# A change to a kernel

A Trainium2 kernel in raw Bass. Each change is traced through the code before it is run; then its result is given, and at the end why.

## The inputs

From the reference program:

~~~python
kernel_name = 'mk_xattn_ffn_d1_seqx_r4_36ae3f'
~~~

The reference program's inputs, by name, type and shape:

~~~text
x: float32 [4, 512, 512]
ctx_512: float32 [4, 512, 128]
L0_xattn_W0: float32 [8, 128, 64]
L0_xattn_a_self0: float32 [8, 64]
L0_xattn_a_neigh0: float32 [8, 64]
L0_xattn_b0: float32 [8, 64]
L0_xattn_W1: float32 [8, 512, 64]
L0_xattn_a_self1: float32 [8, 64]
L0_xattn_a_neigh1: float32 [8, 64]
L0_xattn_b1: float32 [8, 64]
L0_ffn_w_gating: float32 [2, 512, 2048]
L0_ffn_w_linear: float32 [2048, 512]
~~~

## The kernel

This version passes the check below. Parts that the changes do not touch are left out, as marked.

~~~python
from contextlib import ExitStack
import concourse.bass as bass
from concourse import mybir
P = 128
F32 = mybir.dt.float32
BF16 = mybir.dt.bfloat16
FP8 = mybir.dt.float8e4
U32 = mybir.dt.uint32
I32 = mybir.dt.int32
RADD = bass.bass_isa.ReduceOp.add
RMAX = bass.bass_isa.ReduceOp.max
ALU = mybir.AluOpType
ACT = mybir.ActivationFunctionType
AX = mybir.AxisListType
LRELU_ALPHA = 0.2
MASK_VAL = -1e10
LN_EPS = 1e-5
# ... lines 18 to 23 left out
    def add(self, k=1):
        self.n += k
        return self.base + self.n
def dense_program(nc, T):
    x, ctx_in, out = T["x"], T["ctx"], T["out"]
    B, N, D = x.shape
    FI = ctx_in.shape[2]
    H, _, O = T["W0"].shape
    HID = T["wg"].shape[2]
    NT = N // P
    KD = D // P
    HB = HID // P
    assert H * O == D and FI == P and N == 512 and D == 512
    with ExitStack() as st:
        def sb(name, shape, dt=F32):
            return st.enter_context(nc.sbuf_tensor("d_" + name, shape, dt))
        def ps(name, shape, dt=F32):
            return st.enter_context(nc.psum_tensor("d_" + name, shape, dt))
        def sem(name):
            return st.enter_context(nc.semaphore("d_" + name))
        ident = sb("ident", [P, P])
        ident_b = sb("ident_b", [P, P], BF16)
        ones8 = sb("ones8", [H, P])
        W = [sb("W0", [P, 1, D]), sb("W1", [P, KD, D])]
# ... lines 48 to 50 left out
        w_gating = sb("w_gating", [P, 2 * KD, HID], BF16)
        w_linear = sb("w_linear", [P, HB, D], BF16)
        x_t = sb("x_t", [P, NT, D])
        ctx_t = sb("ctx_t", [P, NT, FI])
# ... lines 55 to 76 left out
        gate16 = sb("gate16", [P, N], BF16)
        gelu16 = sb("gelu16", [P, N], BF16)
        up16 = sb("up16", [P, N], BF16)
        act16 = sb("act16", [P, N], BF16)
        acts = sb("acts", [P, HB, N], BF16)
# ... lines 82 to 120 left out
        gate16_ready = sem("gate16_ready")
        gelu_ready = sem("gelu_ready")
        acts_ready = sem("acts_ready")
        fvec = sem("fvec")
        down_ready = sem("down_ready")
        out_ready = sem("out_ready")
        STAGES = 2 * KD + HB // KD
        stage = work[:, :, :].rearrange("p a b -> p (a b)")
# ... lines 129 to 265 left out
        def _(dve):
# ... lines 267 to 277 left out
                    def step(ins):
                        ins.then_inc(vec, 1)
                        dve.wait_ge(vec, count.add())
# ... lines 281 to 285 left out
            with dve.Fori(0, B) as b:
                count = Count(b * VEC_N + 3 * STAGES)
                def step(ins):
                    ins.then_inc(vec, 1)
                    dve.wait_ge(vec, count.add())
                def spacer():
                    V.memset(stat[:, 7:8], 0.0)
                def moments(src, n):
                    for t in range(NT):
                        last = V.bn_stats(bn6[:, t, :], src[:, t, :])
                    step(last)
                    spacer()
                    for t in range(NT):
                        last = V.bn_aggr(mv[:, t, :], bn6[:, t, :])
                    step(last)
                    V.tensor_scalar(std[:, :], mv[:, :, 1], LN_EPS, None, ALU.add).then_inc(var_ready, 1)
                    dve.wait_ge(std_ready, b * 2 + n)
                    step(V.reciprocal(rstd[:, :], std[:, :]))
# ... lines 304 to 311 left out
                for l in range(2):
# ... lines 313 to 323 left out
                    V.tensor_copy(attn_nT[:, :], ps_bc[0:H, :]).then_inc(vec, 1)
                    attn_nT_written = count.add()
                    with dve.Fori(0, H) as h:
                        j = b * (2 * H) + h + l * H
                        hcount = Count(j * HVEC_N)
                        def hstep(ins):
                            ins.then_inc(hvec, 1)
                            dve.wait_ge(hvec, hcount.add())
                        dve.wait_ge(vec, attn_nT_written)
                        V.tensor_scalar(attn_nT1[:, :], attn_nT[:, :], ident[0:H, bass.ds(h, 1)], None,
                                        ALU.mult).then_inc(row_picked, 1)
                        dve.wait_ge(row_spread, j + 1)
                        for t in range(NT):
# ... lines 337 to 342 left out
                            V.tensor_scalar(stat[:, 0:1], stat[:, 2:3], -1.0, None, ALU.mult).then_inc(max_ready, 1)
# ... lines 344 to 350 left out
                    for t in range(NT):
                        last = V.tensor_tensor(gat[:, t, :], gat[:, t, :], bias[:, l, :], ALU.add)
# ... lines 353 to 355 left out
                    last = V.scalar_tensor_tensor(out=gat[:, :, :], in0=work[:, :, :], scalar=-1.0, in1=gat[:, :, :],
                                                  op0=ALU.add, op1=ALU.max)
                    if l == 0:
                        last.then_inc(hidden_ready, 1)
# ... lines 360 to 365 left out
                for t in range(NT):
                    last = V.tensor_scalar(xq8[:, t, :], x_t[:, t, :], mv[:, t, 0:1], rstd[:, t:t + 1],
# ... lines 368 to 371 left out
                with dve.Fori(0, HB) as hb:
                    f = b * HB + hb
                    fcount = Count(f * FVEC_N)
                    def fstep(ins):
                        ins.then_inc(fvec, 1)
                        dve.wait_ge(fvec, fcount.add())
                    dve.wait_ge(gate_ready, b * HB + hb + 1)
                    V.tensor_copy(gate16[:, :], ps_big[:, 0, :]).then_inc(gate16_ready, 1)
                    fstep(V.tensor_copy(up16[:, :], ps_big[:, 1, :]))
                    dve.wait_ge(gelu_ready, f + 1)
                    fstep(V.tensor_tensor(act16[:, :], gelu16[:, :], up16[:, :], ALU.mult))
                    quantise(acts[:, bass.ds(hb, 1), :], act16[:, :], e1[:, :], e2[:, :], fstep).then_inc(acts_ready, 1)
                    fstep(V.tensor_copy(stat[:, 5:6], mv[:, 0, 0:1]))
                    assert fcount.n == FVEC_N
                dve.wait_ge(down_ready, b + 1)
                dve.wait_ge(stored, b * 16)
                for t in range(NT):
                    step(V.tensor_copy(y16[:, :], ps_big[:, t, :]))
                    ins = V.tensor_tensor(out_t[:, t, :], x_t[:, t, :], y16[:, :], ALU.add)
                    if t < NT - 1:
                        step(ins)
                ins.then_inc(out_ready, 1)
                assert count.n == VEC_N
def fast_program(nc, T, bad_flag):
    x, ctx_in, out = T["x"], T["ctx"], T["out"]
    B, N, D = x.shape
    FI = ctx_in.shape[2]
    H, _, O = T["W0"].shape
    HID = T["wg"].shape[2]
    NT, KD, HB = N // P, D // P, HID // P
# ... lines 402 to 407 stand in the diff
        def sem(name):
            return st.enter_context(nc.semaphore("f_" + name))
        ident = sb("ident", [P, P])
        ident_b = sb("ident_b", [P, P], BF16)
        ones = sb("ones", [P, 1])
        x_t = sb("x_t", [P, B * NT, D])
        top8 = sb("top8", [P, B * NT, 8])
# ... lines 415 to 421 stand in the diff
        bias0 = sb("bias0", [P, KD])
        bias1 = sb("bias1", [P, D])
        h_T = sb("h_T", [P, 2, KD, N])
# ... lines 425 to 430 stand in the diff
        std0 = sb("std0", [P, B * NT])
        bn1 = sb("bn1", [P, B * NT, 6])
        mv1 = sb("mv1", [P, B * NT, 2])
        var1 = sb("var1", [P, B * NT])
        std1 = sb("std1", [P, B * NT])
        rstd1 = sb("rstd1", [P, B * NT])
        xq8 = sb("xq8", [P, NT, D], FP8)
# ... lines 438 to 458 stand in the diff
        row = sb("row", [P, 4, B * NT])
# ... lines 460 to 470 stand in the diff
        bias_loaded = sem("bias_loaded")
        late_loaded = sem("late_loaded")
        stage_loaded = [sem(f"stage_loaded{i}") for i in range(RING)]
        consts_zero = sem("consts_zero")
        ident_ready = sem("ident_ready")
        vec = sem("vec")
        src1_ready = sem("src1_ready")
# ... lines 478 to 485 stand in the diff
        std0_ready = sem("std0_ready")
        var_ready = sem("var_ready")
# ... lines 488 to 542 stand in the diff
                    ins = sp.dma_start(stage[:, i % RING, :].rearrange("p (k n) -> p k n", k=KD), wl_dram[i - 2 * KD])
                ins.then_inc(stage_loaded[i % RING], 16)
            for l in range(2):
                for s, name in enumerate(("as", "an")):
                    sp.dma_start(a_vec[:, s, l, :],
# ... lines 548 to 554 stand in the diff
        def _(pool):
            G = nc.gpsimd
            G.memset(ones[:, :], 1.0).then_inc(consts_zero, 1)
            G.memset(ident[:, :], 0.0).then_inc(consts_zero, 1)
            pool.wait_ge(consts_zero, 2)
            G.affine_select(out=ident[:, :], in_=ident[:, :], compare_op=ALU.not_equal, fill=1.0,
# ... lines 561 to 592 stand in the diff
                    pool.wait_ge(prod_used, s)
# ... lines 594 to 635 stand in the diff
                            mm = pe.matmul(dst[:, :], h_T[:, b % 2, k, t * P:(t + 1) * P], W1[:, k, :],
                                           start=(k == 0), stop=(k == KD - 1))
                        mm.then_inc(ready, 1)
                elif kind == "X":
                    pe.wait_ge(xqb_ready, b + 1)
                    for k in range(KD):
                        dst, ready = take((step, k))
                        for t in range(NT):
                            mm = pe.transpose(dst[:, :].bitcast(BF16)[:, t * P:(t + 1) * P],
# ... lines 645 to 713 stand in the diff
                    act.wait_ge(var0_ready, 1)
                    S.activation(std0[:, :], var0[:, :], ACT.Sqrt).then_inc(std0_ready, 1)
                act.wait_ge(var_ready, b + 1)
                S.activation(std1[:, b * NT:(b + 1) * NT], var1[:, b * NT:(b + 1) * NT], ACT.Sqrt).then_inc(std_ready, 1)
            def widen(b):
# ... lines 719 to 725 stand in the diff
                    for k in range(KD):
                        exp_part((step, k), bias0[:, k:k + 1])
# ... lines 728 to 751 stand in the diff
            count = Count(0)
            done = {}
            def did(name, ins):
                ins.then_inc(vec, 1)
                done[name] = count.add()
            def after(*names):
                dve.wait_ge(vec, max(done[n] for n in names))
# ... lines 759 to 781 stand in the diff
                        tile = (f"D{b}", s)
                        n = ELU[tile]
                        dve.wait_ge(exp_ready, n + 1)
# ... lines 785 to 802 stand in the diff
                        did(("min", n), V.tensor_scalar(e[:, n % DE, :], e[:, n % DE, :], 1.0, -1.0, ALU.min, ALU.add))
                    if 2 <= s < NT + 2:
# ... lines 805 to 821 stand in the diff
                    ins = V.bn_aggr(mv1[:, t, :], bn1[:, t, :])
                step(ins)
                V.tensor_scalar(var1[:, b * NT:(b + 1) * NT], mv1[:, b * NT:(b + 1) * NT, 1], LN_EPS, None,
                                ALU.add).then_inc(var_ready, 1)
            def normalise(b):
                dve.wait_ge(std_ready, b + 1)
                step(V.reciprocal(rstd1[:, b * NT:(b + 1) * NT], std1[:, b * NT:(b + 1) * NT]))
                if b:
                    dve.wait_ge(xqb_ready, b)
                for t in range(NT):
                    i = b * NT + t
                    ins = V.tensor_scalar(xq8[:, t, :], x_t[:, i, :], mv1[:, i, 0:1], rstd1[:, i:i + 1],
# ... lines 834 to 864 stand in the diff
                dve.wait_ge(bounds_reduced, 3)
                dve.wait_ge(std0_ready, 1)
                s = [small[:, 8 * i:8 * i + 1] for i in range(8)]
                step(V.tensor_reduce(small[:, 2:4], bound_all[:, :, 0, :], AX.X, ALU.max))
                step(V.tensor_tensor(s[1], small[:, 2:3], small[:, 3:4], ALU.add))
                step(V.tensor_reduce(row[:, 0:1, :].rearrange("p a (s h) -> p (a s) h", s=2),
# ... lines 871 to 877 stand in the diff
                step(V.scalar_tensor_tensor(out=s[6], in0=s[2], scalar=s[4], in1=s[5], op0=ALU.mult, op1=ALU.add))
                step(V.tensor_scalar(s[7], s[6], 2.0 * 1.01, 200.0 + ROUNDING, ALU.mult, ALU.add))
                step(V.reciprocal(row[:, 0, :], std0[:, :]))
                step(V.tensor_tensor(row[:, 1, :], top8[:, :, 0], top8[:, :, 1], ALU.subtract))
                step(V.tensor_tensor(row[:, 1, :], row[:, 1, :], row[:, 0, :], ALU.mult))
                step(V.tensor_tensor(row[:, 2, :], top8[:, :, 0], mv0[:, :, 0], ALU.subtract))
                step(V.tensor_tensor(row[:, 2, :], row[:, 2, :], row[:, 0, :], ALU.mult))
                step(V.tensor_scalar(row[:, 2, :], row[:, 2, :], ROUNDING, s[7], ALU.mult, ALU.add))
                step(V.tensor_scalar(row[:, 1, :], row[:, 1, :], -0.999 * MASK_VAL, None, ALU.mult))
# ... lines 887 to 903 stand in the diff
        bad_flag = st.enter_context(nc.sbuf_tensor("bad_flag", [P, 2], I32))
        fast_program(nc, T, bad_flag)
        redo = nc.values_load(bad_flag[0:1, 0:1], min_val=0, max_val=1)
# ... lines 907 to 915 left out
def kernel(**inputs):
# ... lines 917 to 922 left out
    for short, name in _INS.items():
        a = _np.ascontiguousarray(inputs[name])
        arrays[f"in_{name}_dram"] = a
        T[short] = nc.dram_tensor(f"in_{name}_dram", a.shape, _mybir.dt.from_np(a.dtype), kind="ExternalInput").ap()
    T["out"] = nc.dram_tensor("out_dram", inputs["x"].shape, _mybir.dt.float32, kind="ExternalOutput").ap()
# ... lines 928 to 930 left out
~~~

## The check

Each version is built for the chip and then run in the instruction-level simulator with its race detector on. The run must end, and the outputs must be finite and agree with the reference within bounds. A version can fail by a data race, a semaphore race, a deadlock, NaN or inf, wrong values, a read of memory that it has not written, or a refusal by the build. The simulator fills memory that was never written with NaN and refuses most reads of bytes that still belong to an earlier tile. The race detector takes semaphore waits and drains, with what follows from them, as order. Queue order serves between TensorE's matmuls and transposes, except in the row-tile case below; on another engine it does not order a compute instruction's write after an earlier compute instruction's read, whatever the distance. It also counts as data races, when nothing orders them, two engines on one PSUM bank and 32-partition quadrant, reads included; two matmuls from different row tiles of one tiling mode into one bank and quadrant; and two Pool instructions in which different Q7 cores both read or both write the same 16 partitions, the cores being counted from each operand's start partition. A wait on an engine's compute instruction covers its earlier compute instructions. Most reads of SBUF or PSUM bytes last written under another tensor's name are refused, padding included.

## Change 1, to the kernel above

~~~diff
--- before.py
+++ after.py
@@ -402,6 +402,7 @@
     NP = 2 * KD + HB // KD
     RING = 3
     DE = 4
+    BANKS = 4
     with ExitStack() as st:
         def sb(name, shape, dt=F32):
             return st.enter_context(nc.sbuf_tensor("f_" + name, shape, dt))
@@ -415,7 +416,7 @@
         at8 = sb("at8", [P, B * NT, 8], U32)
         src1 = sb("src1", [P, B * NT], U32)
         src2 = sb("src2", [P, B * NT], U32)
-        ctx_g = sb("ctx_g", [P, B * NT, FI])
+        ctx_t = sb("ctx_t", [P, B * NT, FI])
         ctx_T = sb("ctx_T", [P, 2, N])
         W0 = sb("W0", [P, D])
         W1 = sb("W1", [P, KD, D])
@@ -425,6 +426,7 @@
         y = sb("y", [P, DE, N])
         e = sb("e", [P, DE, N])
         g = sb("g", [P, DE, N])
+        g_src = sb("g_src", [P, NT, N])
         bn0 = sb("bn0", [P, B * NT, 6])
         mv0 = sb("mv0", [P, B * NT, 2])
         var0 = sb("var0", [P, B * NT])
@@ -438,21 +440,24 @@
         xqb = sb("xqb", [P, NT, D], BF16)
         x_T = sb("x_T", [P, 2, KD, N], BF16)
         stage = sb("stage", [P, RING, HID])
-        square = sb("square", [P, HID], BF16)
         w_gating = sb("w_gating", [P, 2 * KD, HID], FP8)
         w_linear = sb("w_linear", [P, HB, D], FP8)
-        gelu = sb("gelu", [P, 2, N], BF16)
+        gate16 = sb("gate16", [P, 2, N], BF16)
+        gelu16 = sb("gelu16", [P, 2, N], BF16)
+        up16 = sb("up16", [P, 3, N], BF16)
+        act16 = sb("act16", [P, 2, N], BF16)
         acts = sb("acts", [P, 2, HB, N], FP8)
         a_vec = sb("a_vec", [P, 2, 2, D])
-        prod = sb("prod", [P, 1 + KD, D])
         score_w = sb("score_w", [P, 2, 1 + KD, H])
-        w0_abs = sb("w0_abs", [P, D])
-        ctx_all = prod[:, :, :].rearrange("p a b -> p (a b)")[:, 0:NT * B * FI]
+        spare = stage[:, :, :].rearrange("p a b -> p (a b)")
+        prod = spare[:, 0:(1 + KD) * D].rearrange("p (c d) -> p c d", d=D)
+        w0_abs = spare[:, (1 + KD) * D:(2 + KD) * D]
+        w0_sum = spare[:, (2 + KD) * D:(3 + KD) * D]
+        square = spare[:, (3 + KD) * D:(3 + KD) * D + HID // 2].bitcast(BF16)
         w_sumsq = sb("w_sumsq", [P, NP])
         out_sum = sb("out_sum", [P, B * NT])
         bound = sb("bound", [P, 2 * (1 + KD) * H])
         bound_all = sb("bound_all", [P, 2, 1 + KD, H])
-        w0_sum = sb("w0_sum", [P, D])
         peak = sb("peak", [P, 2])
         peak_all = sb("peak_all", [P, 2])
         small = sb("small", [P, 64])
@@ -460,11 +465,11 @@
         ok = sb("ok", [P, 2 * B * NT + NP])
         ok_min = sb("ok_min", [P, 1])
         bad = sb("bad", [P, 1])
-        gat_ps = [st.enter_context(nc.psum_tensor(f"f_gat{i}", [P, 512], F32)) for i in range(2)]
+        bank_ps = [st.enter_context(nc.psum_tensor(f"f_bank{i}", [P, 512], F32)) for i in range(BANKS)]
         gate_ps = [st.enter_context(nc.psum_tensor(f"f_gate{i}", [P, 512], F32)) for i in range(2)]
         up_ps = [st.enter_context(nc.psum_tensor(f"f_up{i}", [P, 512], F32)) for i in range(2)]
-        down_ps = [st.enter_context(nc.psum_tensor(f"f_down{i}", [P, 512], F32)) for i in range(2)]
-        src_table = nc.dram_tensor("f_src_table", [B * N, 1], U32).ap()
+        src_table = [nc.dram_tensor(f"f_src_table{b}", [N, 1], U32).ap() for b in range(B)]
+        g_table = [nc.dram_tensor(f"f_g_table{b}", [N, D], F32).ap() for b in range(B)]
         x_loaded = [sem(f"x_loaded{b}") for b in range(B)]
         W0_loaded = sem("W0_loaded")
         W1_loaded = sem("W1_loaded")
@@ -478,8 +483,11 @@
         table_written = [sem(f"table_written{b}") for b in range(B)]
         src2_loaded = [sem(f"src2_loaded{b}") for b in range(B)]
         ctx_loaded = [sem(f"ctx_loaded{b}") for b in range(B)]
-        gat_ready = [sem(f"gat_ready{i}") for i in range(2)]
-        gat_free = [sem(f"gat_free{i}") for i in range(2)]
+        g_written = [sem(f"g_written{i}") for i in range(DE)]
+        g_gathered = [sem(f"g_gathered{b}") for b in range(B)]
+        g_used = sem("g_used")
+        filled = [sem(f"filled{i}") for i in range(BANKS)]
+        drained = [sem(f"drained{i}") for i in range(BANKS)]
         exp_ready = sem("exp_ready")
         elu_done = sem("elu_done")
         var0_ready = sem("var0_ready")
@@ -488,55 +496,73 @@
         std_ready = sem("std_ready")
         xq_ready = sem("xq_ready")
         xqb_ready = sem("xqb_ready")
-        w_cast = sem("w_cast")
+        w_cast = {engine: sem(f"w_cast_{engine}") for engine in ("act", "dve", "pool")}
         w_squared = sem("w_squared")
         gate_up_ready = sem("gate_up_ready")
+        gate16_ready = sem("gate16_ready")
         gelu_ready = sem("gelu_ready")
+        up16_ready = sem("up16_ready")
+        act16_ready = sem("act16_ready")
         act_ready = sem("act_ready")
-        down_ready = sem("down_ready")
-        out_ready = sem("out_ready")
         stored = sem("stored")
         prod_ready = sem("prod_ready")
         prod_used = sem("prod_used")
-        ctx_all_loaded = sem("ctx_all_loaded")
         bound_ready = sem("bound_ready")
         bounds_reduced = sem("bounds_reduced")
         bad_ready = sem("bad_ready")
         bad_summed = sem("bad_summed")
         flag_ready = sem("flag_ready")
-        PLAN = ["C0", "C1", "D0", "D1", "E0", "C2", "D2", "E1", "X0", "C3", "D3", "U0", "E2", "X1",
-                "N0", "U1", "E3", "X2", "N1", "U2", "X3", "N2", "U3", "N3"]
-        tiles = [(s, i) for s in PLAN if s[0] in "CDEX" for i in range({"C": 1, "D": KD, "E": NT, "X": KD}[s[0]])]
-        GAT = {tile: (n % 2, n // 2 + 1) for n, tile in enumerate(tiles)}
+        PLAN = ["C0", "D0", "C1", "D1", "E0", "C2", "D2", "E1", "C3", "D3", "E2", "X0", "U0", "E3", "X1",
+                "U1", "N0", "X2", "U2", "N1", "X3", "U3", "N2", "N3"]
+        tiles = [(s, i) for s in PLAN if s[0] != "U" for i in range({"C": 1, "D": KD, "E": NT, "X": KD, "N": NT}[s[0]])]
+        BANK = {tile: (n % BANKS, n // BANKS + 1) for n, tile in enumerate(tiles)}
         ELU_TILES = [t for t in tiles if t[0][0] in "DE"]
         ELU = {tile: n for n, tile in enumerate(ELU_TILES)}
         E_COUNT = {tile: n + 1 for n, tile in enumerate(t for t in tiles if t[0][0] == "E")}
-        ACT_PLAN = ["C0", "C1", "D0", "W", "D1", "W", "E0", "S0", "C2", "D2", "W", "Q0", "E1", "S1", "X0", "C3", "D3",
-                    "W", "Q1", "U0", "E2", "S2", "X1", "Q2", "U1", "E3", "S3", "X2", "Q3", "U2", "X3", "U3"]
-        DVE_PLAN = ["D0", "D1", "E0", "D2", "L0", "E1", "D3", "L1", "U0", "E2", "N0", "L2", "U1", "F0", "E3", "N1", "L3",
-                    "U2", "N2", "G0", "U3", "N3"]
+        ACT_PLAN = ["C0", "D0", "C1", "D1", "E0", "K0", "K1", "C2", "D2", "E1", "K3", "K4", "C3", "D3", "S0", "E2",
+                    "K6", "K7", "Q0", "S1", "X0", "Q1", "U0", "S2", "E3", "X1", "Q2", "U1", "S3", "W0", "W1", "W2", "W3",
+                    "X2", "Q3", "U2", "W4", "W5", "W6", "W7", "X3", "U3", "W8", "W9", "W10", "W11"]
+        DVE_PLAN = [("D0",), ("D1",), ("E0", "A0", "A1", "A2", "A3", "B0"), ("D2",),
+                    ("E1", "A4", "A5", "A6", "A7", "K2", "B1"), ("D3",), ("R0",), ("L0",),
+                    ("E2", "A8", "A9", "A10", "A11", "K5", "B2"), ("R1",), ("L1",), ("U0",), ("R2",), ("L2",),
+                    ("E3", "A12", "A13", "A14", "A15", "B3"), ("U1",), ("N0", "R3"), ("L3",), ("U2",),
+                    ("N1", "F0", "F1", "F2"), ("U3",), ("N2", "G0"), ("N3",)]
+        CASTER = {i: "pool" if i >= 2 * KD else "dve" if i in (2, 5) else "act" for i in range(NP)}
+        E_ORDER = [s for s in PLAN if s[0] == "E"]
+        def wait_cast(engine, i):
+            engine.wait_ge(w_cast[CASTER[i]], sum(CASTER[j] == CASTER[i] for j in range(i + 1)))
+        def cast_into(i):
+            return w_gating[:, i, :] if i < 2 * KD else \
+                w_linear[:, (i - 2 * KD) * KD:(i - 2 * KD + 1) * KD, :].rearrange("p a b -> p (a b)")
         block = st.enter_context(nc.Block())
         @block.sync
         def _(sp):
-            sp.dma_start(x_t[:, 0:NT, :], x[0].rearrange("(t p) d -> p t d", p=P)).then_inc(x_loaded[0], 16)
-            sp.dma_start(x_t[:, NT:2 * NT, :], x[1].rearrange("(t p) d -> p t d", p=P)).then_inc(x_loaded[1], 16)
+            def load_ctx(b):
+                sp.dma_start(ctx_t[:, b * NT:(b + 1) * NT, :],
+                             ctx_in[b].rearrange("(t p) f -> p t f", p=P)).then_inc(ctx_loaded[b], 16)
+            def load_x(b):
+                sp.dma_start(x_t[:, b * NT:(b + 1) * NT, :],
+                             x[b].rearrange("(t p) d -> p t d", p=P)).then_inc(x_loaded[b], 16)
+            load_ctx(0)
             sp.dma_start(W0[:, :].rearrange("p (h o) -> p h o", h=H),
                          T["W0"].rearrange("h f o -> f h o")).then_inc(W0_loaded, 16)
-            for b in range(2, B):
-                sp.dma_start(x_t[:, b * NT:(b + 1) * NT, :],
-                             x[b].rearrange("(t p) d -> p t d", p=P)).then_inc(x_loaded[b], 16)
             sp.dma_start(bias0[:, :], T["b0"].rearrange("h o -> (h o)").rearrange("(k p) -> p k", p=P),
                          allow_slow_non_contiguous=True).then_inc(bias_loaded, 16)
             sp.dma_start(bias1[:, :], T["b1"].rearrange("h o -> (h o)").partition_broadcast(P)).then_inc(bias_loaded, 16)
+            load_ctx(1)
             for k in range(KD):
                 sp.dma_start(W1[:, k, :].rearrange("p (h o) -> p h o", h=H),
                              T["W1"][:, k * P:(k + 1) * P, :].rearrange("h f o -> f h o")).then_inc(W1_loaded, 16)
+            load_x(0)
+            for b in range(2, B):
+                load_ctx(b)
             wg_dram = T["wg"].rearrange("g (k p) n -> (g k) p n", p=P)
             wl_dram = T["wl"].rearrange("(c k p) n -> c p k n", p=P, k=KD)
             for i in range(NP):
                 if i >= RING:
-                    sp.wait_ge(w_cast, i - RING + 1)
-                    sp.wait_ge(w_squared, i - RING + 1)
+                    wait_cast(sp, i - RING)
+                if i in (1, 3, 7):
+                    load_x({1: 1, 3: 2, 7: 3}[i])
                 if i < 2 * KD:
                     ins = sp.dma_start(stage[:, i % RING, :], wg_dram[i])
                 else:
@@ -548,7 +574,8 @@
                                  T[f"{name}{l}"].rearrange("h o -> (h o)").partition_broadcast(P)).then_inc(late_loaded, 16)
             for b in range(B):
                 for t in range(NT):
-                    sp.wait_ge(out_ready, b * NT + t + 1)
+                    bank, n = BANK[(f"N{b}", t)]
+                    sp.wait_ge(drained[bank], n)
                     sp.dma_start(out[b, t * P:(t + 1) * P, :], x_t[:, b * NT + t, :]).then_inc(stored, 16)
             sp.wait_ge(stored, 16 * B * NT)
         @block.gpsimd
@@ -561,32 +588,39 @@
                             base=0, pattern=[[-1, P]], channel_multiplier=1).then_inc(ident_ready, 1)
             pool.wait_ge(ident_ready, 1)
             G.tensor_copy(ident_b[:, :], ident[:, :]).then_inc(ident_ready, 1)
-            ctx_rows = ctx_in.rearrange("b n f -> (b n) f")
+            def write(b):
+                for t in range(NT):
+                    n = E_COUNT[(f"E{b}", t)]
+                    pool.wait_ge(elu_done, n)
+                    i = ELU[(f"E{b}", t)] % DE
+                    pool.dma_start(g_table[b][t * P:(t + 1) * P, :], g[:, i, :]).then_inc(g_written[i], 16)
             def compose(b):
+                pool.wait_ge(src1_ready, b + 1)
+                pool.dma_start(src_table[b].rearrange("(t p) o -> p (t o)", p=P),
+                               src1[:, b * NT:(b + 1) * NT], allow_slow_non_contiguous=True).then_inc(table_written[b], 16)
                 pool.wait_ge(table_written[b], 16)
                 for t in range(b * NT, (b + 1) * NT):
-                    G.indirect_dma_start(src2[:, t:t + 1], None, src_table,
+                    G.indirect_dma_start(src2[:, t:t + 1], None, src_table[b],
                                          bass.IndirectOffsetOnAxis(ap=src1[:, t:t + 1], axis=0)).then_inc(src2_loaded[b], 16)
             def gather(b):
                 pool.wait_ge(src2_loaded[b], 16 * NT)
-                for t in range(b * NT, (b + 1) * NT):
-                    G.indirect_dma_start(ctx_g[:, t, :], None, ctx_rows,
-                                         bass.IndirectOffsetOnAxis(ap=src2[:, t:t + 1], axis=0)).then_inc(ctx_loaded[b], 16)
+                for t in range(NT):
+                    pool.wait_ge(g_written[ELU[(f"E{b}", t)] % DE], 16 * (b + 1))
+                if b:
+                    pool.wait_ge(g_used, b * NT)
+                for t in range(NT):
+                    G.indirect_dma_start(g_src[:, t, :], None, g_table[b],
+                                         bass.IndirectOffsetOnAxis(ap=src2[:, b * NT + t:b * NT + t + 1], axis=0)).then_inc(g_gathered[b], 16)
             def cast(i):
                 pool.wait_ge(stage_loaded[i % RING], 16 * (i // RING + 1))
-                dst = w_gating[:, i, :] if i < 2 * KD else \
-                    w_linear[:, (i - 2 * KD) * KD:(i - 2 * KD + 1) * KD, :].rearrange("p a b -> p (a b)")
-                G.tensor_copy(dst, stage[:, i % RING, :], saturate=False).then_inc(w_cast, 1)
-            compose(0)
-            compose(1)
-            gather(0)
-            gather(1)
-            compose(2)
-            compose(3)
-            gather(2)
-            gather(3)
-            for i in range(NP):
-                cast(i)
+                G.tensor_copy(cast_into(i), stage[:, i % RING, :], saturate=False).then_inc(w_cast["pool"], 1)
+            for b in range(B):
+                if b == B - 1:
+                    for i in range(2 * KD, NP):
+                        cast(i)
+                write(b)
+                compose(b)
+                gather(b)
             pool.wait_ge(late_loaded, 16 * 4)
             for s in range(2):
                 if s:
@@ -594,42 +628,40 @@
                 for c in range(1 + KD):
                     w = W0[:, :] if c == 0 else W1[:, c - 1, :]
                     G.tensor_tensor(prod[:, c, :], w, a_vec[:, s, min(c, 1), :], ALU.mult).then_inc(prod_ready, 1)
-            pool.wait_ge(prod_used, 2)
-            pool.dma_start(ctx_all.rearrange("p (t f) -> p t f", f=FI),
-                           ctx_rows.rearrange("(t p) f -> p t f", p=P)).then_inc(ctx_all_loaded, 16)
             pool.wait_ge(bound_ready, 3)
             G.partition_all_reduce(bound_all[:, :, :, :].rearrange("p s c h -> p (s c h)"), bound[:, :], P, RADD).then_inc(bounds_reduced, 1)
-            G.partition_all_reduce(w0_sum[:, :], w0_abs[:, :], P, RADD).then_inc(bounds_reduced, 1)
+            G.partition_all_reduce(w0_sum, w0_abs, P, RADD).then_inc(bounds_reduced, 1)
             G.partition_all_reduce(peak_all[:, :], peak[:, :], P, RMAX).then_inc(bounds_reduced, 1)
         @block.tensor
         def _(pe):
             def take(tile):
-                bank, n = GAT[tile]
+                bank, n = BANK[tile]
                 if n > 1:
-                    pe.wait_ge(gat_free[bank], n - 1)
-                return gat_ps[bank], gat_ready[bank]
+                    pe.wait_ge(drained[bank], n - 1)
+                return bank_ps[bank], filled[bank]
+            def wait_drained(*of):
+                for tile in of:
+                    bank, n = BANK[tile]
+                    pe.wait_ge(drained[bank], n)
             pe.wait_ge(ident_ready, 2)
             for step in PLAN:
                 kind, b = step[0], int(step[1])
                 if kind == "C":
-                    pe.wait_ge(ctx_loaded[b], 16 * NT)
+                    pe.wait_ge(ctx_loaded[b], 16)
                     dst, ready = take((step, 0))
                     for t in range(NT):
-                        mm = pe.transpose(dst[:, t * P:(t + 1) * P], ctx_g[:, b * NT + t, :], ident[:, :])
+                        mm = pe.transpose(dst[:, t * P:(t + 1) * P], ctx_t[:, b * NT + t, :], ident[:, :])
                     mm.then_inc(ready, 1)
                 elif kind == "D":
                     pe.wait_ge(W0_loaded, 16)
-                    bank, n = GAT[(f"C{b}", 0)]
-                    pe.wait_ge(gat_free[bank], n)
+                    wait_drained((f"C{b}", 0))
                     for k in range(KD):
                         dst, ready = take((step, k))
                         pe.matmul(dst[:, :], W0[:, k * P:(k + 1) * P], ctx_T[:, b % 2, :],
                                   start=True, stop=True).then_inc(ready, 1)
                 elif kind == "E":
                     pe.wait_ge(W1_loaded, 16 * KD)
-                    for k in range(KD - 2, KD):
-                        bank, n = GAT[(f"D{b}", k)]
-                        pe.wait_ge(gat_free[bank], n)
+                    wait_drained(*((f"D{b}", k) for k in range(KD)))
                     for t in range(NT):
                         dst, ready = take((step, t))
                         for k in range(KD):
@@ -645,69 +677,65 @@
                                               xqb[:, t, k * P:(k + 1) * P], ident_b[:, :])
                         mm.then_inc(ready, 1)
                 elif kind == "U":
-                    for k in range(KD - 2, KD):
-                        bank, n = GAT[(f"X{b}", k)]
-                        pe.wait_ge(gat_free[bank], n)
-                    pe.wait_ge(w_cast, 2 * KD)
+                    wait_drained(*((f"X{b}", k) for k in range(KD)))
+                    for i in range(2 * KD):
+                        if b == 0:
+                            wait_cast(pe, i)
                     for hb in range(HB):
                         i = b * HB + hb
                         if i >= 2:
-                            pe.wait_ge(act_ready, i - 1)
+                            pe.wait_ge(gate16_ready, i - 1)
+                            pe.wait_ge(up16_ready, i - 1)
                         for dst, first in ((gate_ps[i % 2], 0), (up_ps[i % 2], KD)):
                             for k in range(KD):
                                 mm = pe.matmul(dst[:, :], w_gating[:, first + k, hb * P:(hb + 1) * P],
                                                x_T[:, b % 2, k, :], start=(k == 0), stop=(k == KD - 1))
                         mm.then_inc(gate_up_ready, 1)
                 else:
-                    pe.wait_ge(w_cast, NP)
+                    wait_cast(pe, NP - 1)
                     pe.wait_ge(act_ready, HB * (b + 1))
                     for t in range(NT):
-                        i = b * NT + t
-                        if i >= 2:
-                            pe.wait_ge(out_ready, i - 1)
+                        dst, ready = take((step, t))
                         for k in range(HB):
-                            mm = pe.matmul(down_ps[i % 2][:, :], acts[:, b % 2, k, t * P:(t + 1) * P], w_linear[:, k, :],
+                            mm = pe.matmul(dst[:, :], acts[:, b % 2, k, t * P:(t + 1) * P], w_linear[:, k, :],
                                            start=(k == 0), stop=(k == HB - 1))
-                        mm.then_inc(down_ready, 1)
+                        mm.then_inc(ready, 1)
             pe.wait_ge(bad_ready, 1)
-            pe.matmul(gat_ps[0][0:1, 0:1], bad[:, 0:1], ones[:, 0:1], start=True, stop=True).then_inc(bad_summed, 1)
+            pe.matmul(gate_ps[0][0:1, 0:1], bad[:, 0:1], ones[:, 0:1], start=True, stop=True).then_inc(bad_summed, 1)
         @block.scalar
         def _(act):
             S = nc.scalar
             def full(tile):
-                bank, n = GAT[tile]
-                act.wait_ge(gat_ready[bank], n)
-                return gat_ps[bank], gat_free[bank]
-            squares = iter(range(NP))
-            def square_next():
-                i = next(squares, None)
-                if i is not None:
-                    if i:
-                        act.wait_ge(w_squared, i)
-                    act.wait_ge(stage_loaded[i % RING], 16 * (i // RING + 1))
-                    S.activation(square[:, :], stage[:, i % RING, :], ACT.Square,
-                                 accum_out=w_sumsq[:, i:i + 1]).then_inc(w_squared, 1)
+                bank, n = BANK[tile]
+                act.wait_ge(filled[bank], n)
+                return bank_ps[bank], drained[bank]
+            def cast(i):
+                act.wait_ge(stage_loaded[i % RING], 16 * (i // RING + 1))
+                S.activation(cast_into(i), stage[:, i % RING, :], ACT.Copy, saturate=False).then_inc(w_cast["act"], 1)
+            def square_piece(i):
+                if i:
+                    act.wait_ge(w_squared, i)
+                else:
+                    for j in range(NP):
+                        wait_cast(act, j)
+                S.activation(square, cast_into(i), ACT.Square, accum_out=w_sumsq[:, i:i + 1]).then_inc(w_squared, 1)
             def c_part(b):
                 src, free = full((f"C{b}", 0))
                 S.copy(ctx_T[:, b % 2, :], src[:, :]).then_inc(free, 1)
-            for b in range(B):
-                act.wait_ge(src1_ready, b + 1)
-                act.dma_start(src_table[b * N:(b + 1) * N, :].rearrange("(t p) o -> p (t o)", p=P),
-                              src1[:, b * NT:(b + 1) * NT], allow_slow_non_contiguous=True).then_inc(table_written[b], 16)
             act.wait_ge(bias_loaded, 32)
             def exp_part(tile, bias_ap=None):
                 n = ELU[tile]
                 if n >= DE:
                     last = ELU_TILES[n - DE]
                     if last[0][0] == "D":
-                        act.wait_ge(gat_free[GAT[last][0]], GAT[last][1])
+                        act.wait_ge(drained[BANK[last][0]], BANK[last][1])
                     else:
                         act.wait_ge(elu_done, E_COUNT[last])
                 if bias_ap is not None:
                     src, _ = full(tile)
                     S.activation(e[:, n % DE, :], src[:, :], ACT.Exp, bias=bias_ap).then_inc(exp_ready, 1)
                 else:
-                    act.wait_ge(gat_free[GAT[tile][0]], GAT[tile][1])
+                    act.wait_ge(drained[BANK[tile][0]], BANK[tile][1])
                     S.activation(e[:, n % DE, :], y[:, n % DE, :], ACT.Exp).then_inc(exp_ready, 1)
             def sqrt_part(b):
                 if b == B - 1:
@@ -719,7 +747,7 @@
                 act.wait_ge(xq_ready, b + 1)
                 S.copy(xqb[:, :, :], xq8[:, :, :]).then_inc(xqb_ready, 1)
             for step in ACT_PLAN:
-                kind, b = step[0], int(step[1:] or 0)
+                kind, b = step[0], int(step[1:])
                 if kind == "C":
                     c_part(b)
                 elif kind == "D":
@@ -728,24 +756,32 @@
                 elif kind == "E":
                     for t in range(NT):
                         exp_part((step, t))
-                        square_next()
                 elif kind == "S":
                     sqrt_part(b)
                 elif kind == "Q":
                     widen(b)
+                elif kind == "K":
+                    cast(b)
                 elif kind == "W":
-                    square_next()
+                    square_piece(b)
                 elif kind == "X":
                     for k in range(KD):
                         src, free = full((step, k))
                         S.copy(x_T[:, b % 2, k, :], src[:, :].bitcast(BF16)[:, 0:N]).then_inc(free, 1)
                 else:
-                    for hb in range(HB):
-                        i = b * HB + hb
-                        act.wait_ge(gate_up_ready, i + 1)
-                        if i >= 2:
-                            act.wait_ge(act_ready, i - 1)
-                        S.activation(gelu[:, i % 2, :], gate_ps[i % 2][:, :], ACT.Gelu_apprx_tanh).then_inc(gelu_ready, 1)
+                    for hb in range(HB + 1):
+                        if hb < HB:
+                            i = b * HB + hb
+                            act.wait_ge(gate_up_ready, i + 1)
+                            if i >= 2:
+                                act.wait_ge(gelu_ready, i - 1)
+                            S.copy(gate16[:, i % 2, :], gate_ps[i % 2][:, :]).then_inc(gate16_ready, 1)
+                        if hb >= 1:
+                            i = b * HB + hb - 1
+                            act.wait_ge(gate16_ready, i + 1)
+                            if i >= 2:
+                                act.wait_ge(act16_ready, i - 1)
+                            S.activation(gelu16[:, i % 2, :], gate16[:, i % 2, :], ACT.Gelu_apprx_tanh).then_inc(gelu_ready, 1)
         @block.vector
         def _(dve):
             V = nc.vector
@@ -759,23 +795,27 @@
             def step(ins):
                 did("step", ins)
                 after("step")
-            for b in range(B):
+            def largest(t):
+                b = t // NT
                 dve.wait_ge(x_loaded[b], 16)
+                step(V.max(top8[:, t, :], x_t[:, t, :]))
+                ins = V.max_index(at8[:, t, :], top8[:, t, :], x_t[:, t, :])
+                if t % NT == NT - 1:
+                    step(ins)
+                    V.tensor_scalar(src1[:, b * NT:(b + 1) * NT], at8[:, b * NT:(b + 1) * NT, 0], float(N - 1), None,
+                                    ALU.min).then_inc(src1_ready, 1)
+            def moments(b):
                 for t in range(b * NT, (b + 1) * NT):
-                    did(("max", t), V.max(top8[:, t, :], x_t[:, t, :]))
+                    ins = V.bn_stats(bn0[:, t, :], x_t[:, t, :])
+                step(ins)
                 for t in range(b * NT, (b + 1) * NT):
-                    after(("max", t))
-                    ins = V.max_index(at8[:, t, :], top8[:, t, :], x_t[:, t, :])
-                step(ins)
-                V.tensor_scalar(src1[:, b * NT:(b + 1) * NT], at8[:, b * NT:(b + 1) * NT, 0], float(b * N),
-                                float(b * N + N - 1), ALU.add, ALU.min).then_inc(src1_ready, 1)
-            for t in range(B * NT):
-                ins = V.bn_stats(bn0[:, t, :], x_t[:, t, :])
-            step(ins)
-            for t in range(B * NT):
-                ins = V.bn_aggr(mv0[:, t, :], bn0[:, t, :])
-            step(ins)
-            V.tensor_scalar(var0[:, :], mv0[:, :, 1], LN_EPS, None, ALU.add).then_inc(var0_ready, 1)
+                    ins = V.bn_aggr(mv0[:, t, :], bn0[:, t, :])
+                if b == B - 1:
+                    step(ins)
+                    V.tensor_scalar(var0[:, :], mv0[:, :, 1], LN_EPS, None, ALU.add).then_inc(var0_ready, 1)
+            def cast(i):
+                dve.wait_ge(stage_loaded[i % RING], 16 * (i // RING + 1))
+                V.tensor_copy(cast_into(i), stage[:, i % RING, :], saturate=False).then_inc(w_cast["dve"], 1)
             def layer0(b):
                 for s in range(KD + 1):
                     if s < KD:
@@ -785,18 +825,18 @@
                         did(("min", n), V.tensor_scalar(e[:, n % DE, :], e[:, n % DE, :], 1.0, -1.0, ALU.min, ALU.add))
                     if s >= 1:
                         tile = (f"D{b}", s - 1)
-                        n, (bank, _) = ELU[tile], GAT[tile]
+                        n, (bank, _) = ELU[tile], BANK[tile]
                         after(("min", n))
-                        V.scalar_tensor_tensor(out=h_T[:, b % 2, s - 1, :], in0=gat_ps[bank][:, :],
+                        V.scalar_tensor_tensor(out=h_T[:, b % 2, s - 1, :], in0=bank_ps[bank][:, :],
                                                scalar=bias0[:, s - 1:s], in1=e[:, n % DE, :],
-                                               op0=ALU.add, op1=ALU.max).then_inc(gat_free[bank], 1)
-            def layer1(b):
-                for s in range(NT + 4):
+                                               op0=ALU.add, op1=ALU.max).then_inc(drained[bank], 1)
+            def layer1(b, fill):
+                for s in range(max(NT + 2, len(fill))):
                     if s < NT:
                         tile = (f"E{b}", s)
-                        n, (bank, count_) = ELU[tile], GAT[tile]
-                        dve.wait_ge(gat_ready[bank], count_)
-                        V.tensor_tensor(y[:, n % DE, :], gat_ps[bank][:, :], bias1[:, :], ALU.add).then_inc(gat_free[bank], 1)
+                        n, (bank, taken) = ELU[tile], BANK[tile]
+                        dve.wait_ge(filled[bank], taken)
+                        V.tensor_tensor(y[:, n % DE, :], bank_ps[bank][:, :], bias1[:, :], ALU.add).then_inc(drained[bank], 1)
                     if 1 <= s < NT + 1:
                         n = ELU[(f"E{b}", s - 1)]
                         dve.wait_ge(exp_ready, n + 1)
@@ -805,17 +845,22 @@
                         tile = (f"E{b}", s - 2)
                         n = ELU[tile]
                         after(("min", n))
-                        dve.wait_ge(gat_free[GAT[tile][0]], GAT[tile][1])
+                        dve.wait_ge(drained[BANK[tile][0]], BANK[tile][1])
+                        if b:
+                            dve.wait_ge(g_written[n % DE], 16 * b)
                         V.scalar_tensor_tensor(out=g[:, n % DE, :], in0=y[:, n % DE, :], scalar=0.0,
                                                in1=e[:, n % DE, :], op0=ALU.max, op1=ALU.add).then_inc(elu_done, 1)
-                    if 3 <= s < NT + 3:
-                        tile = (f"E{b}", s - 3)
-                        n, t = ELU[tile], b * NT + s - 3
-                        dve.wait_ge(elu_done, E_COUNT[tile])
-                        did(("x", t), V.tensor_tensor(x_t[:, t, :], x_t[:, t, :], g[:, n % DE, :], ALU.add))
-                    if s >= 4:
-                        t = b * NT + s - 4
-                        after(("x", t))
+                    if s < len(fill):
+                        run(fill[s])
+            def residual(b):
+                dve.wait_ge(g_gathered[b], 16 * NT)
+                for s in range(NT + 1):
+                    if s < NT:
+                        t = b * NT + s
+                        V.tensor_tensor(x_t[:, t, :], x_t[:, t, :], g_src[:, s, :], ALU.add).then_inc(g_used, 1)
+                    if s >= 1:
+                        t = b * NT + s - 1
+                        dve.wait_ge(g_used, t + 1)
                         did(("bn", t), V.bn_stats(bn1[:, t, :], x_t[:, t, :]))
                 after(("bn", b * NT + NT - 1))
                 for t in range(b * NT, (b + 1) * NT):
@@ -834,31 +879,50 @@
                                           ALU.subtract, ALU.mult, saturate=False)
                 ins.then_inc(xq_ready, 1)
             def activations(b):
-                for hb in range(HB):
-                    i = b * HB + hb
-                    dve.wait_ge(gelu_ready, i + 1)
-                    V.tensor_tensor(acts[:, b % 2, hb, :], up_ps[i % 2][:, :], gelu[:, i % 2, :], ALU.mult,
-                                    saturate=False).then_inc(act_ready, 1)
-            def output(b):
-                for t in range(b * NT, (b + 1) * NT):
-                    dve.wait_ge(down_ready, t + 1)
-                    V.scalar_tensor_tensor(out=x_t[:, t, :], in0=down_ps[t % 2][:, :], scalar=1.0, in1=x_t[:, t, :],
-                                           op0=ALU.mult, op1=ALU.add, accum_out=out_sum[:, t:t + 1]).then_inc(out_ready, 1)
-            def score_weights():
-                for s in range(2):
-                    dve.wait_ge(prod_ready, (1 + KD) * (s + 1))
-                    for c in range(1 + KD):
-                        ins = V.tensor_reduce(score_w[:, s, c, :], prod[:, c, :].rearrange("p (h o) -> p h o", h=H),
-                                              AX.X, ALU.add)
-                    ins.then_inc(prod_used, 1)
+                for s in range(HB + 2):
+                    if s < HB:
+                        i = b * HB + s
+                        dve.wait_ge(gate_up_ready, i + 1)
+                        if i >= 3:
+                            dve.wait_ge(act16_ready, i - 2)
+                        V.tensor_copy(up16[:, i % 3, :], up_ps[i % 2][:, :]).then_inc(up16_ready, 1)
+                    if 1 <= s < HB + 1:
+                        i = b * HB + s - 1
+                        dve.wait_ge(gelu_ready, i + 1)
+                        dve.wait_ge(up16_ready, i + 1)
+                        if i >= 2:
+                            dve.wait_ge(act_ready, i - 1)
+                        V.tensor_tensor(act16[:, i % 2, :], up16[:, i % 3, :], gelu16[:, i % 2, :],
+                                        ALU.mult).then_inc(act16_ready, 1)
+                    if s >= 2:
+                        i = b * HB + s - 2
+                        dve.wait_ge(act16_ready, i + 1)
+                        V.tensor_copy(acts[:, b % 2, s - 2, :], act16[:, i % 2, :], saturate=False).then_inc(act_ready, 1)
+            out_count = {}
+            def output(b, fill):
+                for s in range(NT):
+                    t = b * NT + s
+                    bank, taken = BANK[(f"N{b}", s)]
+                    dve.wait_ge(filled[bank], taken)
+                    V.scalar_tensor_tensor(out=x_t[:, t, :], in0=bank_ps[bank][:, :], scalar=1.0, in1=x_t[:, t, :],
+                                           op0=ALU.mult, op1=ALU.add, accum_out=out_sum[:, t:t + 1]).then_inc(drained[bank], 1)
+                    if s < len(fill):
+                        run(fill[s])
+            def score_weights(s):
+                dve.wait_ge(prod_ready, (1 + KD) * (s + 1))
+                for c in range(1 + KD):
+                    ins = V.tensor_reduce(score_w[:, s, c, :], prod[:, c, :].rearrange("p (h o) -> p h o", h=H),
+                                          AX.X, ALU.add)
+                ins.then_inc(prod_used, 1)
+            def peaks():
                 dve.wait_ge(prod_used, 2)
                 flat = score_w[:, :, :, :].rearrange("p s c h -> p (s c h)")
                 V.scalar_tensor_tensor(out=bound[:, :], in0=flat, scalar=-1.0, in1=flat,
                                        op0=ALU.mult, op1=ALU.max).then_inc(bound_ready, 1)
-                V.scalar_tensor_tensor(out=w0_abs[:, :], in0=W0[:, :], scalar=-1.0, in1=W0[:, :],
+                V.scalar_tensor_tensor(out=w0_abs, in0=W0[:, :], scalar=-1.0, in1=W0[:, :],
                                        op0=ALU.mult, op1=ALU.max).then_inc(bound_ready, 1)
-                dve.wait_ge(ctx_all_loaded, 16)
-                V.tensor_reduce(peak[:, 0:1], ctx_all, AX.X, ALU.max, apply_absolute_value=True)
+                V.tensor_reduce(peak[:, 0:1], ctx_t[:, :, :].rearrange("p t f -> p (t f)"), AX.X, ALU.max,
+                                apply_absolute_value=True)
                 V.tensor_reduce(peak[:, 1:2], bias0[:, :], AX.X, ALU.max, apply_absolute_value=True).then_inc(bound_ready, 1)
             def check_rows():
                 rows = B * NT
@@ -871,7 +935,7 @@
                                      bound_all[:, :, 1:, :].rearrange("p s c h -> p s h c"), AX.X, ALU.add))
                 step(V.tensor_reduce(small[:, 4:6], row[:, 0:1, :].rearrange("p a (s h) -> p (a s) h", s=2), AX.X, ALU.max))
                 step(V.tensor_tensor(s[2], small[:, 4:5], small[:, 5:6], ALU.add))
-                step(V.tensor_reduce(s[3], w0_sum[:, :], AX.X, ALU.max))
+                step(V.tensor_reduce(s[3], w0_sum, AX.X, ALU.max))
                 step(V.tensor_scalar(s[4], s[3], peak_all[:, 0:1], peak_all[:, 1:2], ALU.mult, ALU.add))
                 step(V.tensor_scalar(s[4], s[4], 1.0, None, ALU.max))
                 step(V.tensor_tensor(s[5], s[1], peak_all[:, 0:1], ALU.mult))
@@ -887,17 +951,41 @@
                 step(V.tensor_tensor(ok[:, 0:rows], row[:, 1, :], row[:, 2, :], ALU.is_gt))
                 dve.wait_ge(w_squared, NP)
                 step(V.tensor_scalar(ok[:, rows:rows + NP], w_sumsq[:, :], 0.99 * 240.0 ** 2, None, ALU.is_lt))
-            for name in DVE_PLAN:
-                kind, b = name[0], int(name[1])
-                {"D": layer0, "E": layer1, "L": normalise, "U": activations, "N": output,
-                 "F": lambda _: score_weights(), "G": lambda _: check_rows()}[kind](b)
-            dve.wait_ge(out_ready, B * NT)
+            def run(name, fill=()):
+                kind, b = name[0], int(name[1:])
+                if kind == "A":
+                    largest(b)
+                elif kind == "B":
+                    moments(b)
+                elif kind == "K":
+                    cast(b)
+                elif kind == "D":
+                    layer0(b)
+                elif kind == "E":
+                    layer1(b, fill)
+                elif kind == "R":
+                    residual(b)
+                elif kind == "L":
+                    normalise(b)
+                elif kind == "U":
+                    activations(b)
+                elif kind == "N":
+                    output(b, fill)
+                elif kind == "F":
+                    score_weights(b) if b < 2 else peaks()
+                else:
+                    check_rows()
+            for name, *fill in DVE_PLAN:
+                run(name, fill)
+            for s in range(NT):
+                bank, taken = BANK[(f"N{B - 1}", s)]
+                dve.wait_ge(drained[bank], taken)
             step(V.tensor_tensor(row[:, 3, :], out_sum[:, :], out_sum[:, :], ALU.subtract))
             step(V.tensor_scalar(ok[:, B * NT + NP:], row[:, 3, :], 0.0, None, ALU.is_equal))
             step(V.tensor_reduce(ok_min[:, :], ok[:, :], AX.X, ALU.min))
             V.tensor_scalar(bad[:, :], ok_min[:, :], -1.0, 1.0, ALU.mult, ALU.add).then_inc(bad_ready, 1)
             dve.wait_ge(bad_summed, 1)
-            V.tensor_scalar(bad_flag[0:1, 0:1], gat_ps[0][0:1, 0:1], 1.0, None, ALU.min).then_inc(flag_ready, 1)
+            V.tensor_scalar(bad_flag[0:1, 0:1], gate_ps[0][0:1, 0:1], 1.0, None, ALU.min).then_inc(flag_ready, 1)
             dve.wait_ge(flag_ready, 1)
 def program(nc, T):
     with ExitStack() as st:
~~~

### Trace

1. The hunks in order.
- BANKS=4; ctx_g becomes ctx_t; g_src is new.
- gate16/gelu16/up16/act16 replace gelu.
- prod, w0_abs, w0_sum and square become views of `stage`.
- PSUM becomes bank_ps[4] + gate_ps[2] + up_ps[2]; src_table and g_table are per batch.
- g_written, g_gathered, g_used, filled, drained, a w_cast dict and the gate16/up16/act16 semaphores are new; the plans are rewritten.
- SP loads are reordered, and the stage wait is only on the cast.
- Pool writes g to DRAM, composes, gathers g_src and casts pieces 8..11. PE, ACT and DVE follow the new plans; the flag matmul moves to gate_ps[0].

2. Space. Removed: square 4096, gelu 2048, prod 10240, w0_abs 2048, w0_sum 2048, in all 20480 bytes per partition. Added: g_src 8192, the 16-bit tiles 2048+2048+3072+2048, in all 17408. SBUF use shrinks. PSUM is 4+2+2=8 banks of 2 KiB, which is exactly the memory.

3. Meaning. The old code gathered context rows through src2 before the layers. The new code runs the row-wise layers on ungathered context and gathers their result with the same src2. src1 is now local, `min(N-1)`, and src_table[b] and g_table[b] have N rows, so the indices stay inside. The result is unchanged.

4. Banks. `take` waits drained[bank] >= n-1, and each drain follows filled n. D tiles are read by ACT (exp), then by DVE after exp_ready, then drained; E tiles by DVE alone. Tile n cannot be filled before n-1 is drained, so increments from ACT and DVE on one semaphore are ordered. N tiles are drained by the DVE add, and SP waits on that count. No two engines meet on a bank.

5. Feed-forward ring, i=0, 2, 63. PE waits gate16_ready and up16_ready i-1, so both readers of i-2 have finished. The gate16 write waits gelu_ready i-1; the gelu16 write waits act16_ready i-1; the up16 write i waits act16_ready i-2, freeing slot i-3; the act16 write waits act_ready i-1. At i=63 these are 62, 62, 62, 61 and 62, all reached by the preceding trips. acts[0] is rewritten in U2, after N0 on DVE, whose filled waits cover PE's reads.

6. g ring. D and E steps have four tiles each, so ELU n%4 equals t. For b>0 the g write waits `g_written[n % DE]` >= 16*b. gather(b) waits 16*(b+1) on each slot, and g_used b*4 before rewriting g_src. residual waits g_gathered[b] 64 and then g_used t+1 before bn_stats. These accesses are closed.

7. Can the plans deadlock? R0 needs E0's elu and src1 from A3, both earlier on DVE. L0 needs S0, which stands before E2 on ACT. L1 needs S1 and Q0, both before U0. Piece 6 waits cast 3 (K3), piece 8 waits cast 5 (DVE in E2), and piece 11 waits cast 8 (Pool, after gather(2), which needs R1). x[3] loads at i=7 after cast 4, before A12. N0 holds R3, which needs only gather(3) and so E3 and R2. S3 follows R3's var_ready, and L3 follows. F0..F2 need late_loaded, then prod_ready and prod_used in turn. G0 needs w_squared 12, which ACT reaches after U3 without waiting on N2. No cycle appears.

8. Other reuse. ctx_T[0] is rewritten in C2 after ACT has gone through D0; h_T[0] in D2 after DVE has gone through E0; x_T[0] in X2 after ACT's U0. xqb in Q1 follows X0 on ACT. peaks reads ctx_t, whose loads reach DVE through PE and exp_ready. gate_ps[0] is reused only after bad_ready, which follows U3's gelu waits.

9. Stage aliasing, in floats: slots are 0..2047, 2048..4095, 4096..6143. prod is 0..2559, w0_abs 2560..3071, w0_sum 3072..3583, square 3584..4607. All belong to one tensor name, so the name rule is met. ACT's first square waits for all 12 casts, so its write over slots 1 and 2 is safe.

10. Is the prod write ordered after the casts that read slots 0 and 1? The last readers are piece 9 (slot 0) and piece 10 (slot 1), both Pool's `G.tensor_copy(cast_into(i), stage[:, i % RING, :]...)`. Then Pool runs `G.tensor_tensor(prod[:, c, :], ...)`, with c=0 over 0..511 and c=4 over 2048..2559. This is a Pool write after a Pool read, which queue order does not cover in the check. A wait is needed.

11. Waits between them on Pool. late_loaded: SP issues those loads after waiting cast 11-3=8, which is w_cast pool >= 1 and covers piece 8 only. elu_done for E3: DVE, ACT and PE up to E3 wait only for casts 0..7; PE's `wait_cast(pe, NP - 1)` is in N0, later than E3. src1_ready 4 comes from A15 in E3. g_used 12 comes from R2, earlier still. None covers piece 9 or 10.

12. Remaining waits after the casts: table_written[3], src2_loaded[3] and g_written, all of DMAs that Pool issues after the casts. The Trainium skill's DMA page says completion increments come from the SDMA engines once the data has landed; they are not completions of a Pool compute instruction. No w_cast["pool"] wait guards the issue of those DMAs. Whether the detector counts such a DMA as following Pool's earlier copies is the one doubtful link; the GPSIMD page says consecutive Pool instructions are not held back by completion.

13. Later writes there are covered: w0_abs on DVE follows prod_ready 10, an instruction of Pool after the casts, and w0_sum follows bound_ready. Only the first prod writes are exposed.

14. Weighing. Counts, banks and values hold, and no hang is found. The single exposed place is prod over `stage` slots 0 and 1 against Pool's own casts 9 and 10, with w_cast["pool"] waited on Pool nowhere. The forecast is a data race there, tempered by the chance that the waits on Pool-issued DMAs count as order.

Verdict before the run: it fails with a data race (chance of passing: 42 in 100).

### Result

The version failed with a data race.

~~~text
RaceCondition: Single-core race (core 0)
WRITE(f_stage) without proper synchronization with prior op READ(f_stage) which is Pool instruction #50, but this WRITE is only synchronized with Pool instructions through #49.
Prior Instruction I-260 :  PL TensorCopy wait:S[f_stage_loaded0]>=64 out=[dt.float8e4@f_w_linear_set+2048:[[8192, 128], [1, 2048]]] in=[dt.float32@f_stage_set:[[6144, 128], [1, 2048]]]  update:S[f_w_cast_pool]++1
Current Instruction I-307 :  PL TensorTensor wait:S[f_late_loaded]>=64 out=[dt.float32@f_stage_set:[[6144, 128], [1, 512]]] in=[dt.float32@f_W0_set:[[512, 128], [1, 512]], dt.float32@f_a_vec_set:[[2048, 128], [1, 512]]] op=AluOpType.mult  update:S[f_prod_ready]++1
~~~

## Trying a fix

Step 10 found it: READ #50 is cast 9 (offset 2048, S[f_stage_loaded0]>=64), the WRITE is `prod` with c=0. Through #49 means cast 8, as step 11 counted; step 12's DMA waits do not help. Pool must await all four of its casts first.

~~~diff
--- before.py
+++ after.py
@@ -622,4 +622,5 @@
                 compose(b)
                 gather(b)
+            wait_cast(pool, NP - 1)
             pool.wait_ge(late_loaded, 16 * 4)
             for s in range(2):
~~~

`wait_cast(pool, NP - 1)` becomes a wait for 4 on `w_cast["pool"]`, reached by casts 8 to 11, which Pool issued earlier, so it cannot deadlock. It orders casts 9 and 10 before every `prod` write, and through `prod_ready` and `bound_ready` before `w0_abs` and `w0_sum`. `square` already waits for all casts. No space changes. The remaining risk is a second fault or wrong values that the race hid. Chance of passing: 86 in 100.

The patched version passed the check.

The run confirms that the wait closes the reported race and that no second fault stood behind it in the check; the patched version was not run on a chip. The wait is real order, but it serves the check: by the chip paragraph below, each core already keeps that order on its own partitions. "Pool must await all four of its casts first" is too strong: a count of 3 covers casts 9 and 10, and cast 11 reads slot 2, which `prod` does not touch. The patch thus also orders cast 11 before `prod`, which the fault does not ask for.

## Why change 1 failed

The deciding rule comes from the check: off TensorE, queue order does not order a compute instruction's write after an earlier compute instruction's read, whatever the distance. Before the change `prod` was its own tensor and shared no bytes with `stage`.

For a chip, the GPSIMD page says core k starts the next Pool instruction only after finishing its share of the last. Both operands span all 128 partitions from the same start, so one core reads and rewrites each partition. By that page only the checker objects.

The trace in hindsight. Steps 10 and 11 decided it and hold: the `prod` writes over slots 0 and 1 meet Pool's own casts, and `late_loaded` covers piece 8 only.

The result settles the doubt in step 12: waits on DMAs that Pool issued after the casts did not order the casts' reads. Piece 10 against the c=4 write is the same fault by the code; the message does not name that pair, and the wait in the patched version covers it too.

To carry over. When a scratch tensor becomes a view of a buffer that the same non-TensorE engine read earlier, this check asks for a wait or drain that covers the last reads of the bytes the view takes, before the first write to them. A wait on a load that is gated by an older read covers that read and its engine's earlier ones, not the reads after it.
